# Group 1's conditioning weights move from the SP per-sample loads to Pool indirect gathers, with separate semaphores for group 1 and for groups 2 and 3

A Trainium2 kernel in raw Bass, reviewed for correctness before it was run.

## The reference

~~~python
import numpy as np
import jax
import jax.numpy as jnp
def _softmax(x, axis=-1):
    return jax.nn.softmax(x, axis=axis)
def _gelu(x):
    return jax.nn.gelu(x, approximate=True)
def _silu(x):
    return jax.nn.silu(x)
def _sigmoid(x):
    return jax.nn.sigmoid(x)
def _layernorm(x, axis=-1, eps=1e-05):
    m = jnp.mean(x, axis=axis, keepdims=True)
    v = jnp.var(x, axis=axis, keepdims=True)
    return (x - m) / jnp.sqrt(v + eps)
def _scatter_add(tgt, idx, src, axis=0):
    return tgt.at[idx].add(src)
def _segment_sum(src, seg, n):
    return jax.ops.segment_sum(src, seg, n)
kernel_name = 'mk_adaln_attn_ffn_d1_seqx_r8_a1fa77'
def setup_inputs(seed: int=0):
    np.random.seed(seed)
    _w = jnp.asarray
    def _rec_inputs():
        import jax
        import jax.numpy as jnp
        _rk = jax.random.key(seed)
        x = -7.109e-05 + 0.9999 * jax.random.normal(jax.random.fold_in(_rk, 1), (64, 32, 256), jnp.float32)
        _lenS = 32 - jax.random.randint(jax.random.fold_in(_rk, 7), (64,), 0, max(1, 32 // 4) + 1, jnp.int32)
        _lenS2 = 32 - jax.random.randint(jax.random.fold_in(_rk, 8), (64,), 0, max(1, 32 // 4) + 1, jnp.int32)
        itok_B_1_198 = jax.random.randint(jax.random.fold_in(_rk, 11), (64,), 1, 199, jnp.int32)
        itok_B_0_6 = jax.random.randint(jax.random.fold_in(_rk, 12), (64,), 0, 7, jnp.int32)
        return (x, itok_B_1_198, itok_B_0_6)
    x, itok_B_1_198, itok_B_0_6 = _rec_inputs()
    def _L0_cond_setup():
        import jax, jax.numpy as jnp
        import numpy as np
        B, C, T = (128, 32, 256)
        S, D = (200, 32)
        key = jax.random.key(seed)
        k1, k2, k3 = jax.random.split(key, 3)
        x = jax.random.normal(k1, (B, C, T), dtype=jnp.float32)
        conditions = jax.random.randint(k2, (B,), 0, S, dtype=jnp.int64)
        weights = jax.random.normal(k3, (S, C, D), dtype=jnp.float32) / jnp.sqrt(jnp.float32(C))
        return {'x': x, 'conditions': conditions, 'weights': weights}
    _L0_cond_all = _L0_cond_setup()
    _L0_cond_in = {k: v for k, v in _L0_cond_all.items() if k in ('weights',)}
    del _L0_cond_all
    def _L0_attn_setup():
        import jax, jax.numpy as jnp
        import numpy as np
        D_MODEL = 256
        D_INNER = 512
        LN_EPS = 1e-05
        key = jax.random.key(seed)
        k1, k2, k3, k4 = jax.random.split(key, 4)
        B, S = (2, 512)
        x = jax.random.normal(k1, (B, S, D_MODEL), dtype=jnp.float32)
        gamma = jnp.ones((D_MODEL,), dtype=jnp.float32)
        beta = jnp.zeros((D_MODEL,), dtype=jnp.float32)
        W_in = jax.random.normal(k2, (2 * D_INNER, D_MODEL), dtype=jnp.float32) * 0.02
        W_out = jax.random.normal(k3, (D_MODEL, D_INNER), dtype=jnp.float32) * 0.02
        dt_min, dt_max = (0.001, 0.1)
        dt = jax.random.uniform(k4, (D_INNER,), dtype=jnp.float32) * (dt_max - dt_min) + dt_min
        return {'x': x, 'gamma': gamma, 'beta': beta, 'W_in': W_in, 'W_out': W_out, 'dt': dt}
    _L0_attn_all = _L0_attn_setup()
    _L0_attn_in = {k: v for k, v in _L0_attn_all.items() if k in ('gamma', 'beta', 'W_in', 'W_out', 'dt')}
    del _L0_attn_all
    def _L0_cond2_setup():
        import jax, jax.numpy as jnp
        import numpy as np
        B, T, D_IN, D_OUT = (16, 256, 256, 256)
        N_ADAPTERS, RANK = (8, 16)
        key = jax.random.key(seed)
        k_x, k_w, k_a, k_b, k_s, k_idx = jax.random.split(key, 6)
        x = jax.random.normal(k_x, (B, T, D_IN), dtype=jnp.float32)
        W = jax.random.normal(k_w, (D_OUT, D_IN), dtype=jnp.float32) * (1.0 / np.sqrt(D_IN))
        A = jax.random.normal(k_a, (N_ADAPTERS, RANK, D_IN), dtype=jnp.float32) * 0.02
        Bm = jax.random.normal(k_b, (N_ADAPTERS, D_OUT, RANK), dtype=jnp.float32) * 0.02
        scalings = jnp.ones((N_ADAPTERS,), dtype=jnp.float32)
        adapter_idx = jax.random.randint(k_idx, (B,), 0, N_ADAPTERS, dtype=jnp.int32)
        return {'x': x, 'W': W, 'A': A, 'Bm': Bm, 'scalings': scalings, 'adapter_idx': adapter_idx}
    _L0_cond2_all = _L0_cond2_setup()
    _L0_cond2_in = {k: v for k, v in _L0_cond2_all.items() if k in ('W', 'A', 'Bm', 'scalings')}
    del _L0_cond2_all
    def _L0_ffn_setup():
        import jax, jax.numpy as jnp
        import numpy as np
        EPS = 1e-07
        def per_token_quant_int8(x, eps=EPS):
            absmax = jnp.max(jnp.abs(x), axis=-1, keepdims=True)
            scale = jnp.maximum(absmax, eps) / 127.0
            q = jnp.clip(jnp.round(x / scale), -128, 127).astype(jnp.int8)
            return (q, scale)
        key = jax.random.key(seed)
        k1, k2, k3, k4 = jax.random.split(key, 4)
        B, S, IN, OUT = (4, 512, 256, 256)
        x = jax.random.normal(k1, (B, S, IN), dtype=jnp.float32)
        weight = jax.random.randint(k2, (OUT, IN), -127, 128, dtype=jnp.int32).astype(jnp.int8)
        w_scale = jax.random.uniform(k3, (OUT, 1), dtype=jnp.float32) * 0.01 + 0.0001
        bias = jax.random.normal(k4, (OUT,), dtype=jnp.float32)
        return {'x': x, 'weight': weight, 'w_scale': w_scale, 'bias': bias}
    _L0_ffn_all = _L0_ffn_setup()
    _L0_ffn_in = {k: v for k, v in _L0_ffn_all.items() if k in ('weight', 'w_scale', 'bias')}
    del _L0_ffn_all
    return {'x': x, 'itok_B_1_198': itok_B_1_198, 'itok_B_0_6': itok_B_0_6, 'L0_cond_weights': _L0_cond_in['weights'], 'L0_attn_gamma': _L0_attn_in['gamma'], 'L0_attn_beta': _L0_attn_in['beta'], 'L0_attn_W_in': _L0_attn_in['W_in'], 'L0_attn_W_out': _L0_attn_in['W_out'], 'L0_attn_dt': _L0_attn_in['dt'], 'L0_cond2_W': _L0_cond2_in['W'], 'L0_cond2_A': _L0_cond2_in['A'], 'L0_cond2_Bm': _L0_cond2_in['Bm'], 'L0_cond2_scalings': _L0_cond2_in['scalings'], 'L0_ffn_weight': _L0_ffn_in['weight'], 'L0_ffn_w_scale': _L0_ffn_in['w_scale'], 'L0_ffn_bias': _L0_ffn_in['bias']}
def reference(x, itok_B_1_198, itok_B_0_6, L0_cond_weights, L0_attn_gamma, L0_attn_beta, L0_attn_W_in, L0_attn_W_out, L0_attn_dt, L0_cond2_W, L0_cond2_A, L0_cond2_Bm, L0_cond2_scalings, L0_ffn_weight, L0_ffn_w_scale, L0_ffn_bias):
    import jax
    import jax.numpy as jnp
    def _L0_cond_ref(x, conditions, weights):
        import jax, jax.numpy as jnp
        import numpy as np
        B, C, T = (128, 32, 256)
        S, D = (200, 32)
        w = weights[conditions]
        return jnp.einsum('bct,bcd->bdt', x, w)
    def _L0_attn_ref(x, gamma, beta, W_in, W_out, dt):
        import jax, jax.numpy as jnp
        import numpy as np
        D_MODEL = 256
        D_INNER = 512
        LN_EPS = 1e-05
        identity = x
        mu = jnp.mean(x, axis=-1, keepdims=True)
        var = jnp.mean(jnp.square(x - mu), axis=-1, keepdims=True)
        xn = (x - mu) * jax.lax.rsqrt(var + LN_EPS) * gamma + beta
        projected = jnp.einsum('bsd,ed->bse', xn, W_in)
        z, gate = jnp.split(projected, 2, axis=-1)
        z_gated = z * jax.nn.sigmoid(jnp.clip(z, -15.0, 15.0))
        dt_weights = jax.nn.softmax(-dt)
        z_temporal = z_gated * dt_weights
        output = z_temporal * jax.nn.silu(jnp.clip(gate, -15.0, 15.0))
        output = jnp.einsum('bse,de->bsd', output, W_out)
        return output + identity
    def _L0_cond2_ref(x, W, A, Bm, scalings, adapter_idx):
        import jax, jax.numpy as jnp
        import numpy as np
        B, T, D_IN, D_OUT = (16, 256, 256, 256)
        N_ADAPTERS, RANK = (8, 16)
        H = jnp.einsum('btd,od->bto', x, W)
        A_b = A[adapter_idx]
        B_b = Bm[adapter_idx]
        s_b = scalings[adapter_idx]
        xa = jnp.einsum('btd,brd->btr', x, A_b)
        delta = jnp.einsum('btr,bor->bto', xa, B_b)
        delta = jax.lax.stop_gradient(delta * s_b[:, None, None])
        return H + delta
    def _L0_ffn_ref(x, weight, w_scale, bias):
        import jax, jax.numpy as jnp
        import numpy as np
        EPS = 1e-07
        def per_token_quant_int8(x, eps=EPS):
            absmax = jnp.max(jnp.abs(x), axis=-1, keepdims=True)
            scale = jnp.maximum(absmax, eps) / 127.0
            q = jnp.clip(jnp.round(x / scale), -128, 127).astype(jnp.int8)
            return (q, scale)
        q, in_scale = per_token_quant_int8(x)
        acc = jnp.einsum('bsk,nk->bsn', q, weight, preferred_element_type=jnp.int32)
        out = acc.astype(jnp.float32) * in_scale * w_scale[:, 0] + bias
        return out.astype(jnp.float16)
    x = x + _L0_attn_ref(_L0_cond_ref(x, itok_B_1_198, L0_cond_weights), L0_attn_gamma, L0_attn_beta, L0_attn_W_in, L0_attn_W_out, L0_attn_dt)
    x = x + _L0_ffn_ref(_L0_cond2_ref(x, L0_cond2_W, L0_cond2_A, L0_cond2_Bm, L0_cond2_scalings, itok_B_0_6), L0_ffn_weight, L0_ffn_w_scale, L0_ffn_bias)
    return x
_drawn_inputs = setup_inputs
def setup_inputs(seed=0):
    import zlib
    import numpy as np
    out = dict(_drawn_inputs(seed))
    spreads = {'L0_attn_gamma': (1.0, 0.6), 'L0_attn_beta': (0.0, 2.0), 'L0_cond2_scalings': (1.0, 0.6)}
    factors = {'L0_attn_W_in': 8.0, 'L0_attn_W_out': 8.0, 'L0_attn_dt': 34.878}
    for name, (base, spread) in spreads.items():
        noise = np.random.default_rng([zlib.crc32(name.encode()), seed]).standard_normal(out[name].shape)
        drawn = base * np.exp(spread * noise) if base else spread * noise
        out[name] = jnp.asarray(drawn.astype(out[name].dtype))
    for name, factor in factors.items():
        out[name] = (out[name] * factor).astype(out[name].dtype)
    return out
~~~

## The kernel before

This version passed the check below.

~~~python
from contextlib import ExitStack
import numpy as np
import concourse.bass as bass
from concourse import mybir
P = 128
BATCH, CH, D = 64, 32, 256
ROWS = BATCH * CH
GROUPS = 4
TILES = ROWS // P // GROUPS
N = TILES * P
KD = D // P
INNER = 512
CHUNKS = INNER // P
PER_TILE = P // CH
ADAPTERS, RANK = 8, 16
STATES = 200
LN_EPS = 1e-5
Q_EPS = 1e-7
ROUND = 12582912.0
SIG_LO = float(1.0 / (1.0 + np.exp(15.0)))
SIG_HI = float(1.0 / (1.0 + np.exp(-15.0)))
F32 = mybir.dt.float32
F32R = mybir.dt.float32r
BF16 = mybir.dt.bfloat16
F16 = mybir.dt.float16
I32 = mybir.dt.int32
I8 = mybir.dt.int8
ALU = mybir.AluOpType
ACT = mybir.ActivationFunctionType
AX = mybir.AxisListType
def build(nc, t_in, out):
    ctx = ExitStack()
    with ctx:
        def sb(name, shape, dt=F32):
            return ctx.enter_context(nc.sbuf_tensor(name, shape, dt))
        def sem(name):
            return ctx.enter_context(nc.semaphore(name))
        xrow = sb("xrow", [P, GROUPS, TILES, D])
        cond = sb("cond", [P, GROUPS * TILES], I32)
        condf = sb("condf", [P, GROUPS * TILES])
        condi = sb("condi", [P, GROUPS * TILES], I32)
        widx = sb("widx", [P, GROUPS * TILES], I32)
        wcond = sb("wcond", [P, GROUPS * TILES, CH])
        wdiag = sb("wdiag", [P, TILES, P])
        adapt = sb("adapt", [P, BATCH], I32)
        adaptf = sb("adaptf", [P, BATCH])
        lmask = sb("lmask", [P, BATCH])
        cols = sb("cols", [P, 3])
        gb = sb("gb", [P, 2 * KD])
        ident = sb("ident", [P, P])
        identb = sb("identb", [P, P], BF16)
        roundb = sb("roundb", [P, 1])
        expo = sb("expo", [P, 2])
        lneps = sb("lneps", [P, 2])
        minus1 = sb("minus1", [P, 2])
        win = sb("win", [P, KD, 2 * INNER])
        win_hi = sb("win_hi", [P, KD, 2 * INNER], F32R)
        win_lo = sb("win_lo", [P, KD, 2 * INNER], F32R)
        wout = sb("wout", [P, CHUNKS, D])
        wout_hi = sb("wout_hi", [P, CHUNKS, D], F32R)
        wout_lo = sb("wout_lo", [P, CHUNKS, D], F32R)
        wc = sb("wc", [P, KD, D])
        wc_hi = sb("wc_hi", [P, KD, D], F32R)
        wc_lo = sb("wc_lo", [P, KD, D], F32R)
        la = sb("la", [P, KD, P])
        la_hi = sb("la_hi", [P, KD, P], F32R)
        la_lo = sb("la_lo", [P, KD, P], F32R)
        lb = sb("lb", [P, D])
        wq8 = sb("wq8", [P, KD, D // 4], I32)
        wqb = sb("wqb", [P, KD, D], BF16)
        wscale = sb("wscale", [P, D])
        fbias = sb("fbias", [P, D])
        dtrow = sb("dtrow", [P, INNER])
        dtcol = sb("dtcol", [P, CHUNKS])
        dtmin = sb("dtmin", [P, 1])
        dtexp = sb("dtexp", [P, INNER])
        dtsum = sb("dtsum", [P, 1])
        dtinv = sb("dtinv", [P, 1])
        dtw = sb("dtw", [P, CHUNKS])
        stats = sb("stats", [P, TILES, 6])
        meanvar = sb("meanvar", [P, TILES, 2])
        vareps = sb("vareps", [P, TILES])
        rstd = sb("rstd", [P, TILES])
        negmean = sb("negmean", [P, TILES])
        shift = sb("shift", [P, TILES])
        sigtest = sb("sigtest", [P, 1])
        xn = sb("xn", [P, TILES, D])
        xnt = sb("xnt", [P, KD, N])
        xnt_hi = sb("xnt_hi", [P, KD, N], F32R)
        xnt_lo = sb("xnt_lo", [P, KD, N], F32R)
        gclip = sb("gclip", [P, 2, N])
        gsig = sb("gsig", [P, 2, N])
        zsig = sb("zsig", [P, 2, N])
        gsilu = sb("gsilu", [P, 2, N])
        zsilu = sb("zsilu", [P, 2, N])
        o = sb("o", [P, 2, N])
        o_hi = sb("o_hi", [P, CHUNKS, N], F32R)
        o_lo = sb("o_lo", [P, CHUNKS, N], F32R)
        x1 = sb("x1", [P, TILES, D])
        x1t_hi = sb("x1t_hi", [P, KD, N], F32R)
        x1t_lo = sb("x1t_lo", [P, KD, N], F32R)
        xam = sb("xam", [P, N])
        ymax = sb("ymax", [P, TILES])
        yscale = sb("yscale", [P, TILES])
        yinv = sb("yinv", [P, TILES])
        qf = sb("qf", [P, TILES, D])
        qb = sb("qb", [P, TILES, D], BF16)
        qt = sb("qt", [P, KD, N], BF16)
        f1 = sb("f1", [P, TILES, D])
        f16 = sb("f16", [P, TILES, D], F16)
        ps_gz = [ctx.enter_context(nc.psum_tensor(f"ps_gz{k}", [P, N], F32)) for k in range(3)]
        ps_o = ctx.enter_context(nc.psum_tensor("ps_o", [P, TILES, D], F32))
        ps_head = ctx.enter_context(nc.psum_tensor("ps_head", [P, 2, D], F32))
        ps_tail = [ctx.enter_context(nc.psum_tensor(f"ps_tail{k}", [P, 2, D], F32)) for k in range(2)]
        def gate_bank(c):
            return ps_gz[2 * c % 3]
        def z_bank(c):
            return ps_gz[(2 * c + 1) % 3]
        def head_bank(s, b):
            return ps_tail[b] if isinstance(s, int) and s == 0 else ps_head
        def flat(bank):
            return bank[:, :, :].rearrange("p a b -> p (a b)")
        in_cond, in_cols, in_adapt = sem("in_cond"), sem("in_cols"), sem("in_adapt")
        in_ident, in_gb, in_win, in_wout = sem("in_ident"), sem("in_gb"), sem("in_win"), sem("in_wout")
        in_dtrow, in_dtcol, in_wc, in_la = sem("in_dtrow"), sem("in_dtcol"), sem("in_wc"), sem("in_la")
        in_lb, in_wq, in_wscale, in_fbias = sem("in_lb"), sem("in_wq"), sem("in_wscale"), sem("in_fbias")
        in_x = sem("in_x")
        in_wcond0 = [sem(f"in_wcond0_{t}") for t in range(TILES)]
        in_wcond = sem("in_wcond")
        out_done = sem("out_done")
        idx_f, idx_done, cond_done, zeroed, consts = (
            sem("idx_f"), sem("idx_done"), sem("cond_done"), sem("zeroed"), sem("consts"))
        dt_min, dt_exp, dt_inv, dt_w = sem("dt_min"), sem("dt_exp"), sem("dt_inv"), sem("dt_w")
        wout_scaled, hi_w, lo_w, mask_f, mask_done = (
            sem("wout_scaled"), sem("hi_w"), sem("lo_w"), sem("mask_f"), sem("mask_done"))
        wq_done, idb_done = sem("wq_done"), sem("idb_done")
        diag_first, diag_done, h_ps, st_done, mv_done = (
            sem("diag_first"), sem("diag_done"), sem("h_ps"), sem("st_done"), sem("mv_done"))
        ve_done, std_done, rstd_done, xn_done = sem("ve_done"), sem("std_done"), sem("rstd_done"), sem("xn_done")
        xnt_ps, xnt_done, xnhi_done, xnlo_done = (
            sem("xnt_ps"), sem("xnt_done"), sem("xnhi_done"), sem("xnlo_done"))
        g_ps, z_ps, gclip_done, gsig_done = sem("g_ps"), sem("z_ps"), sem("gclip_done"), sem("gsig_done")
        zsig_done, zheld_done, gsilu_done = sem("zsig_done"), sem("zheld_done"), sem("gsilu_done")
        zsilu_done, o_done, ohi_done, olo_done, wout_ps = (
            sem("zsilu_done"), sem("o_done"), sem("ohi_done"), sem("olo_done"), sem("wout_ps"))
        sum_done, x1_done, x1kept_done, x1t_ps, x1hi_done, x1lo_done = (
            sem("sum_done"), sem("x1_done"), sem("x1kept_done"), sem("x1t_ps"), sem("x1hi_done"), sem("x1lo_done"))
        xa_ps, xam_done, y_ps, ymax_done = sem("xa_ps"), sem("xam_done"), sem("y_ps"), sem("ymax_done")
        yscale_done, yinv_done, qf_done, qb_done = (
            sem("yscale_done"), sem("yinv_done"), sem("qf_done"), sem("qb_done"))
        qt_ps, qt_done, f_ps, f1_done = sem("qt_ps"), sem("qt_done"), sem("f_ps"), sem("f1_done")
        f16_done, out_ready = sem("f16_done"), sem("out_ready")
        x_dram = t_in["x"].rearrange("(s t p) d -> s p t d", s=GROUPS, p=P)
        out_dram = out.rearrange("(s t p) d -> s p t d", s=GROUPS, p=P)
        def steady(turn, eng):
            turn(0)
            with eng.Fori(1, GROUPS - 1) as i:
                turn(i)
            turn(GROUPS - 1)
            turn(GROUPS)
        def first(i):
            return isinstance(i, int) and i == 0
        def last_gated(i):
            return isinstance(i, int) and i == GROUPS - 1
        def drained(i):
            return isinstance(i, int) and i == GROUPS
        def after(eng, s, value):
            if not (isinstance(value, int) and value <= 0):
                eng.wait_ge(s, value)
        block = ctx.enter_context(nc.Block())
        @block.sync
        def _(sp):
            sp.dma_start(cond[:, :], t_in["cond"]).then_inc(in_cond, 16)
            sp.dma_start(cols[:, :], t_in["cols"]).then_inc(in_cols, 16)
            sp.dma_start(xrow[:, 0], x_dram[0]).then_inc(in_x, 16)
            sp.dma_start(ident[:, :], t_in["ident"]).then_inc(in_ident, 16)
            sp.dma_start(dtrow[:, :], t_in["dt"].rearrange("(a d) -> a d", a=1).broadcast_to([P, INNER]))\
                .then_inc(in_dtrow, 16)
            sp.dma_start(wout[:, :, :], t_in["wout"]).then_inc(in_wout, 16)
            sp.wait_ge(in_x, 16)
            sp.dma_start(xrow[:, 1], x_dram[1]).then_inc(in_x, 16)
            sp.dma_start(wc[:, :, :], t_in["wc"]).then_inc(in_wc, 16)
            sp.dma_start(wq8[:, :, :], t_in["wq"]).then_inc(in_wq, 16)
            sp.dma_start(wscale[:, :], t_in["wscale"].rearrange("(a d) -> a d", a=1).broadcast_to([P, D]))\
                .then_inc(in_wscale, 16)
            sp.dma_start(fbias[:, :], t_in["fbias"].rearrange("(a d) -> a d", a=1).broadcast_to([P, D]))\
                .then_inc(in_fbias, 16)
            table = t_in["wcond"].rearrange("(n c) d -> n c d", c=CH)
            sp.wait_ge(cond_done, 1)
            states = condi[:, :].rearrange("p (t o) -> p t o", o=1)
            with sp.Fori(TILES, GROUPS * TILES) as t:
                for j in range(PER_TILE):
                    part = slice(j * CH, (j + 1) * CH)
                    state = sp.value_load(states[j * CH:j * CH + 1, t, :], min_val=0, max_val=STATES - 1)
                    sp.dma_start(wcond[part, t, :], table[state]).then_inc(in_wcond, 16)
            for s in range(2, GROUPS):
                sp.wait_ge(in_x, 16 * s)
                sp.dma_start(xrow[:, s], x_dram[s]).then_inc(in_x, 16)
            with sp.Fori(0, GROUPS) as s:
                for b in range(2):
                    sp.wait_ge(out_ready, 2 * s + b + 1)
                    sp.dma_start(out_dram[s][:, 2 * b:2 * b + 2, :],
                                 xrow[:, s, 2 * b:2 * b + 2, :]).then_inc(out_done, 16)
            sp.wait_ge(out_done, 16 * 2 * GROUPS)
        @block.tensor
        def _(pe):
            mm = nc.tensor.matmul
            def split_mm(dst, stat, mov, start, stop, **kw):
                mm(dst, stat[0], mov[0], start=start, stop=False, **kw)
                mm(dst, stat[0], mov[1], start=False, stop=False, **kw)
                return mm(dst, stat[1], mov[0], start=False, stop=stop, **kw)
            def mix(s, b):
                if b == 0:
                    pe.wait_ge(in_x, 16 * (s + 1))
                if first(s):
                    pe.wait_ge(diag_first, b + 1)
                elif b == 0:
                    pe.wait_ge(diag_done, s)
                else:
                    pe.wait_ge(xn_done, 2 * s + 1)
                for t in range(2 * b, 2 * b + 2):
                    last = mm(head_bank(s, b)[:, t % 2, :], wdiag[:, t, :], xrow[:, s, t, :],
                              start=True, stop=True)
                last.then_inc(h_ps, 1)
            def xn_transpose(s, k):
                if k == 0:
                    pe.wait_ge(xn_done, 2 * s + 2)
                elif not first(s):
                    pe.wait_ge(xnt_done, 2 * s + 1)
                dst = flat(head_bank(s, k))
                for t in range(TILES):
                    last = nc.tensor.transpose(dst[:, t * P:(t + 1) * P], xn[:, t, k * P:(k + 1) * P],
                                               ident[:, :])
                last.then_inc(xnt_ps, 1)
            def w_in(s, c):
                n = CHUNKS * s + c
                for gate in (True, False):
                    bank, col = (gate_bank(c), INNER + c * P) if gate else (z_bank(c), c * P)
                    if gate:
                        free, value = ((gclip_done, n), (zsilu_done, n - 1), (zsilu_done, n - 1),
                                       (zsilu_done, n - 1))[c]
                    else:
                        free, value = ((zsilu_done, n), (gclip_done, n), (gclip_done, n), (gclip_done, n))[c]
                    after(pe, free, value)
                    for k in range(KD):
                        if c == 0 and gate:
                            pe.wait_ge(xnlo_done, 2 * s + k + 1)
                        last = split_mm(bank[:, :], (win_hi[:, k, col:col + P], win_lo[:, k, col:col + P]),
                                        (xnt_hi[:, k, :], xnt_lo[:, k, :]), k == 0, k == KD - 1)
                    last.then_inc(g_ps if gate else z_ps, 1)
            def w_out(s, c):
                pe.wait_ge(olo_done, CHUNKS * s + c + 1)
                for t in range(TILES):
                    if c == 0 and t % 2 == 0:
                        after(pe, x1_done, 2 * (s - 1) + t // 2 + 1)
                    rows = slice(t * P, (t + 1) * P)
                    last = split_mm(ps_o[:, t, :], (o_hi[:, c, rows], o_lo[:, c, rows]),
                                    (wout_hi[:, c, :], wout_lo[:, c, :]),
                                    c == 0 and t % 2 == 0, c == CHUNKS - 1, skip_group_check=True)
                    if c == CHUNKS - 1 and t % 2 == 1:
                        last.then_inc(sum_done, 1)
                if c < CHUNKS - 1:
                    last.then_inc(wout_ps, 1)
            def x1_transpose(s, b):
                pe.wait_ge(x1_done, 2 * s + b + 1)
                for k in range(KD):
                    for t in range(2 * b, 2 * b + 2):
                        last = nc.tensor.transpose(ps_tail[b][:, k, t % 2 * P:(t % 2 + 1) * P],
                                                   x1[:, t, k * P:(k + 1) * P], ident[:, :])
                last.then_inc(x1t_ps, 1)
            def lora_a(s, b):
                half = slice(b * N // 2, (b + 1) * N // 2)
                pe.wait_ge(x1lo_done, 2 * s + b + 1)
                for k in range(KD):
                    last = split_mm(ps_tail[b][:, 0, :], (la_hi[:, k, :], la_lo[:, k, :]),
                                    (x1t_hi[:, k, half], x1t_lo[:, k, half]), k == 0, k == KD - 1)
                last.then_inc(xa_ps, 1)
            def project(s, b):
                pe.wait_ge(xam_done, 2 * s + b + 1)
                for t in range(2 * b, 2 * b + 2):
                    rows = slice(t * P, (t + 1) * P)
                    dst = ps_tail[b][:, t % 2, :]
                    for k in range(KD):
                        split_mm(dst, (x1t_hi[:, k, rows], x1t_lo[:, k, rows]),
                                 (wc_hi[:, k, :], wc_lo[:, k, :]), k == 0, False)
                    last = mm(dst, xam[:, rows], lb[:, :], start=False, stop=True)
                last.then_inc(y_ps, 1)
            def q_transpose(s, b):
                pe.wait_ge(qb_done, 2 * s + b + 1)
                dst = ps_tail[b][:, 0, :].bitcast(BF16)
                for k in range(KD):
                    for t in range(2 * b, 2 * b + 2):
                        at = k * 2 * P + t % 2 * P
                        last = nc.tensor.transpose(dst[:, at:at + P], qb[:, t, k * P:(k + 1) * P], identb[:, :])
                last.then_inc(qt_ps, 1)
            def ffn(s, b):
                pe.wait_ge(qt_done, 2 * s + b + 1)
                for t in range(2 * b, 2 * b + 2):
                    for k in range(KD):
                        last = mm(ps_tail[b][:, t % 2, :], qt[:, k, t * P:(t + 1) * P], wqb[:, k, :],
                                  start=(k == 0), stop=(k == KD - 1))
                last.then_inc(f_ps, 1)
            def turn(i):
                s = i - 1
                tail, gated, head = not first(i), not drained(i), not (last_gated(i) or drained(i))
                if gated:
                    w_in(i, 0)
                if head:
                    mix(i + 1, 0)
                if tail:
                    w_out(s, 3)
                if gated:
                    w_in(i, 1)
                if tail:
                    x1_transpose(s, 0)
                    x1_transpose(s, 1)
                if gated:
                    if first(i):
                        pe.wait_ge(lo_w, 2)
                    w_out(i, 0)
                if tail:
                    lora_a(s, 0)
                    lora_a(s, 1)
                if head:
                    mix(i + 1, 1)
                if gated:
                    w_in(i, 2)
                if tail:
                    project(s, 0)
                if head:
                    xn_transpose(i + 1, 0)
                if gated:
                    w_out(i, 1)
                if head:
                    xn_transpose(i + 1, 1)
                if tail:
                    project(s, 1)
                if gated:
                    w_in(i, 3)
                if tail:
                    q_transpose(s, 0)
                if gated:
                    w_out(i, 2)
                if tail:
                    q_transpose(s, 1)
                    ffn(s, 0)
                    ffn(s, 1)
                if first(i):
                    pe.wait_ge(lo_w, 4)
                    pe.wait_ge(in_lb, 16)
                    pe.wait_ge(wq_done, 1)
                    pe.wait_ge(idb_done, 1)
            mix(0, 0)
            mix(0, 1)
            pe.wait_ge(in_ident, 16)
            xn_transpose(0, 0)
            xn_transpose(0, 1)
            pe.wait_ge(lo_w, 1)
            steady(turn, pe)
        @block.vector
        def _(dve):
            def diagonal(s, j):
                w = wcond[:, :, :].rearrange("p (s t) d -> p s t d", t=TILES)
                part = slice(j * CH, (j + 1) * CH)
                return nc.vector.tensor_copy(wdiag[part, :, part], w[part, s, :, :])
            def head_stats(s, b):
                two = slice(2 * b, 2 * b + 2)
                dve.wait_ge(h_ps, 2 * s + b + 1)
                for t in range(2 * b, 2 * b + 2):
                    last = nc.vector.bn_stats(stats[:, t, :], head_bank(s, b)[:, t % 2, :])
                last.then_inc(st_done, 1)
                dve.wait_ge(st_done, 2 * s + b + 1)
                nc.vector.tensor_tensor(xrow[:, s, two, :], head_bank(s, b)[:, :, :], xrow[:, s, two, :],
                                        ALU.add)
                for t in range(2 * b, 2 * b + 2):
                    last = nc.vector.bn_aggr(meanvar[:, t, :], stats[:, t, :])
                last.then_inc(mv_done, 1)
            def xn_low(s, k):
                dve.wait_ge(xnhi_done, 2 * s + k + 1)
                nc.vector.tensor_tensor(xnt_lo[:, k, :], xnt[:, k, :], xnt_hi[:, k, :].bitcast(F32),
                                        ALU.subtract).then_inc(xnlo_done, 1)
            def gate_clip(s, c):
                dve.wait_ge(g_ps, CHUNKS * s + c + 1)
                after(dve, gsilu_done, CHUNKS * s + c - 1)
                nc.vector.tensor_scalar(gclip[:, c % 2, :], gate_bank(c)[:, :], 15.0, -15.0,
                                        ALU.min, ALU.max).then_inc(gclip_done, 1)
            def z_silu(s, c):
                n = CHUNKS * s + c + 1
                dve.wait_ge(zsig_done, n)
                nc.vector.tensor_scalar(zsig[:, c % 2, :], zsig[:, c % 2, :], SIG_HI, SIG_LO,
                                        ALU.min, ALU.max).then_inc(zheld_done, 1)
                dve.wait_ge(zheld_done, n)
                nc.vector.tensor_tensor(zsilu[:, c % 2, :], z_bank(c)[:, :], zsig[:, c % 2, :],
                                        ALU.mult).then_inc(zsilu_done, 1)
            def combine(s, c):
                n = CHUNKS * s + c + 1
                dve.wait_ge(zsilu_done, n)
                dve.wait_ge(gsilu_done, n)
                after(dve, olo_done, n - 2)
                nc.vector.tensor_tensor(o[:, c % 2, :], zsilu[:, c % 2, :], gsilu[:, c % 2, :],
                                        ALU.mult).then_inc(o_done, 1)
            def residual(s, b):
                two = slice(2 * b, 2 * b + 2)
                dve.wait_ge(sum_done, 2 * s + b + 1)
                nc.vector.tensor_tensor(x1[:, two, :], ps_o[:, two, :], xrow[:, s, two, :],
                                        ALU.add).then_inc(x1_done, 1)
            def x1_low(s, b):
                half = slice(b * N // 2, (b + 1) * N // 2)
                dve.wait_ge(x1hi_done, 2 * s + b + 1)
                nc.vector.tensor_tensor(x1t_lo[:, :, half], ps_tail[b][:, :, :],
                                        x1t_hi[:, :, half].bitcast(F32), ALU.subtract).then_inc(x1lo_done, 1)
            def lora_mask(s, b):
                per = TILES * PER_TILE // 2
                half = slice(b * N // 2, (b + 1) * N // 2)
                dve.wait_ge(xa_ps, 2 * s + b + 1)
                m = lmask[:, :].rearrange("p (s b) -> p s b", b=2 * per)[:, s, b * per:(b + 1) * per]
                nc.vector.tensor_tensor(
                    xam[:, half].rearrange("p (b c) -> p b c", c=CH),
                    ps_tail[b][:, 0, :].rearrange("p (b c) -> p b c", c=CH),
                    m.rearrange("p (b o) -> p b o", o=1).broadcast_to([P, per, CH]),
                    ALU.mult).then_inc(xam_done, 1)
            def row_scale(s, b):
                n = 2 * s + b + 1
                two = slice(2 * b, 2 * b + 2)
                dve.wait_ge(y_ps, n)
                nc.vector.tensor_reduce(ymax[:, two], ps_tail[b][:, :, :], AX.X, ALU.max,
                                        apply_absolute_value=True).then_inc(ymax_done, 1)
                dve.wait_ge(ymax_done, n)
                nc.vector.tensor_scalar(yscale[:, two], ymax[:, two], Q_EPS, 1.0 / 127.0,
                                        ALU.max, ALU.mult).then_inc(yscale_done, 1)
                dve.wait_ge(yscale_done, n)
                nc.vector.reciprocal(yinv[:, two], yscale[:, two]).then_inc(yinv_done, 1)
            def q_cast(s, b):
                two = slice(2 * b, 2 * b + 2)
                dve.wait_ge(qf_done, 2 * s + b + 1)
                nc.vector.tensor_scalar(qb[:, two, :], qf[:, two, :], ROUND, None,
                                        ALU.subtract).then_inc(qb_done, 1)
            def rescale(s, b):
                dve.wait_ge(f_ps, 2 * s + b + 1)
                if last_gated(s):
                    dve.wait_ge(f16_done, 2 * s + b - 1)
                for t in range(2 * b, 2 * b + 2):
                    last = nc.vector.scalar_tensor_tensor(
                        out=f1[:, t, :], in0=ps_tail[b][:, t % 2, :], scalar=yscale[:, t:t + 1],
                        in1=wscale[:, :], op0=ALU.mult, op1=ALU.mult)
                last.then_inc(f1_done, 1)
            def low_weights(n, lo, w, hi):
                dve.wait_ge(hi_w, n)
                nc.vector.tensor_tensor(lo[:, :, :], w[:, :, :], hi[:, :, :].bitcast(F32),
                                        ALU.subtract).then_inc(lo_w, 1)
            nc.vector.memset(wdiag[:, :, :], 0.0).then_inc(zeroed, 1)
            nc.vector.memset(expo[:, :], -0.5).then_inc(consts, 1)
            nc.vector.memset(lneps[:, :], LN_EPS).then_inc(consts, 1)
            nc.vector.memset(minus1[:, :], -1.0).then_inc(consts, 1)
            nc.vector.memset(roundb[:, :], ROUND).then_inc(consts, 1)
            dve.wait_ge(in_cond, 16)
            nc.vector.tensor_scalar(condf[:, :], cond[:, :], 0, STATES - 1, ALU.max, ALU.min).then_inc(idx_f, 1)
            dve.wait_ge(idx_f, 1)
            dve.wait_ge(in_cols, 16)
            nc.vector.tensor_scalar(widx[:, :], condf[:, :], float(CH), cols[:, 0:1],
                                    ALU.mult, ALU.add).then_inc(idx_done, 1)
            nc.vector.tensor_copy(condi[:, :], condf[:, :]).then_inc(cond_done, 1)
            dve.wait_ge(zeroed, 1)
            for t in range(TILES):
                dve.wait_ge(in_wcond0[t], 16)
                for j in range(PER_TILE):
                    part = slice(j * CH, (j + 1) * CH)
                    last = nc.vector.tensor_copy(wdiag[part, t, part], wcond[part, t, :])
                if t % 2:
                    last.then_inc(diag_first, 1)
            head_stats(0, 0)
            head_stats(0, 1)
            low_weights(1, win_lo, win, win_hi)
            dve.wait_ge(in_dtrow, 16)
            nc.vector.tensor_reduce(dtmin[:, :], dtrow[:, :], AX.X, ALU.min).then_inc(dt_min, 1)
            xn_low(0, 0)
            xn_low(0, 1)
            dve.wait_ge(dt_exp, 2)
            nc.vector.reciprocal(dtinv[:, :], dtsum[:, :]).then_inc(dt_inv, 1)
            dve.wait_ge(dt_inv, 1)
            nc.vector.tensor_scalar(dtw[:, :], dtcol[:, :], dtinv[:, 0:1], None, ALU.mult).then_inc(dt_w, 1)
            dve.wait_ge(dt_w, 1)
            dve.wait_ge(in_wout, 16)
            for c in range(CHUNKS):
                last = nc.vector.tensor_scalar(wout[:, c, :], wout[:, c, :], dtw[:, c:c + 1], None, ALU.mult)
            last.then_inc(wout_scaled, 1)
            def tail_weights():
                low_weights(3, wc_lo, wc, wc_hi)
                low_weights(4, la_lo, la, la_hi)
                dve.wait_ge(in_adapt, 16)
                nc.vector.tensor_copy(adaptf[:, :], adapt[:, :]).then_inc(mask_f, 1)
                dve.wait_ge(mask_f, 1)
                nc.vector.tensor_scalar(lmask[:, :], adaptf[:, :], cols[:, 1:2], cols[:, 2:3],
                                        ALU.is_equal, ALU.mult).then_inc(mask_done, 1)
                dve.wait_ge(mask_done, 1)
                nc.vector.tensor_copy(identb[:, :], ident[:, :]).then_inc(idb_done, 1)
                dve.wait_ge(in_wq, 16)
                nc.vector.tensor_copy(wqb[:, :, :].rearrange("p k d -> p (k d)"),
                                      wq8[:, :, :].rearrange("p k w -> p (k w)").bitcast(I8)).then_inc(wq_done, 1)
                dve.wait_ge(in_wscale, 16)
            def turn(i):
                s = i - 1
                tail, gated, head = not first(i), not drained(i), not (last_gated(i) or drained(i))
                if head:
                    if first(i):
                        dve.wait_ge(in_wcond, 16 * BATCH * (GROUPS - 1) // GROUPS)
                    for j in range(PER_TILE):
                        last = diagonal(i + 1, j)
                    last.then_inc(diag_done, 1)
                if gated:
                    gate_clip(i, 0)
                    if first(i):
                        low_weights(2, wout_lo, wout, wout_hi)
                    z_silu(i, 0)
                if head:
                    head_stats(i + 1, 0)
                if gated:
                    combine(i, 0)
                if tail:
                    residual(s, 0)
                    residual(s, 1)
                if gated:
                    gate_clip(i, 1)
                if tail:
                    x1_low(s, 0)
                    x1_low(s, 1)
                if gated:
                    z_silu(i, 1)
                    combine(i, 1)
                if tail:
                    lora_mask(s, 0)
                    lora_mask(s, 1)
                if first(i):
                    tail_weights()
                if head:
                    head_stats(i + 1, 1)
                if gated:
                    gate_clip(i, 2)
                    z_silu(i, 2)
                    combine(i, 2)
                if tail:
                    row_scale(s, 0)
                    q_cast(s, 0)
                    row_scale(s, 1)
                if gated:
                    gate_clip(i, 3)
                if tail:
                    q_cast(s, 1)
                if gated:
                    z_silu(i, 3)
                    combine(i, 3)
                if head:
                    xn_low(i + 1, 0)
                    xn_low(i + 1, 1)
                if tail:
                    rescale(s, 0)
                    rescale(s, 1)
            steady(turn, dve)
        @block.scalar
        def _(act):
            def normalise(s, b):
                act.wait_ge(rstd_done, 2 * s + b + 1)
                for t in range(2 * b, 2 * b + 2):
                    last = nc.scalar.activation(xn[:, t, :], head_bank(s, b)[:, t % 2, :], ACT.Identity,
                                                bias=shift[:, t:t + 1], scale=rstd[:, t:t + 1])
                last.then_inc(xn_done, 1)
            def xn_affine(s, k):
                act.wait_ge(xnt_ps, 2 * s + k + 1)
                after(act, xnlo_done, 2 * s + k - 1)
                nc.scalar.activation(xnt[:, k, :], flat(head_bank(s, k)), ACT.Identity,
                                     bias=gb[:, KD + k:KD + k + 1], scale=gb[:, k:k + 1]).then_inc(xnt_done, 1)
            def xn_high(s, k):
                act.wait_ge(xnt_done, 2 * s + k + 1)
                after(act, z_ps, CHUNKS * s)
                nc.scalar.copy(xnt_hi[:, k, :], xnt[:, k, :]).then_inc(xnhi_done, 1)
            def gate_sigmoid(s, c):
                n = CHUNKS * s + c + 1
                act.wait_ge(gclip_done, n)
                after(act, gsilu_done, n - 2)
                nc.scalar.activation(gsig[:, c % 2, :], gclip[:, c % 2, :], ACT.Sigmoid).then_inc(gsig_done, 1)
            def z_sigmoid(s, c):
                n = CHUNKS * s + c + 1
                act.wait_ge(z_ps, n)
                after(act, zsilu_done, n - 2)
                nc.scalar.activation(zsig[:, c % 2, :], z_bank(c)[:, :], ACT.Sigmoid).then_inc(zsig_done, 1)
            def o_high(s, c):
                act.wait_ge(o_done, CHUNKS * s + c + 1)
                if c < CHUNKS - 1:
                    after(act, wout_ps, (CHUNKS - 1) * (s - 1) + c + 1)
                else:
                    after(act, sum_done, 2 * s)
                nc.scalar.copy(o_hi[:, c, :], o[:, c % 2, :]).then_inc(ohi_done, 1)
            def x1_keep(s, b):
                two = slice(2 * b, 2 * b + 2)
                act.wait_ge(x1_done, 2 * s + b + 1)
                nc.scalar.copy(xrow[:, s, two, :], x1[:, two, :]).then_inc(x1kept_done, 1)
            def x1_high(s, b):
                half = slice(b * N // 2, (b + 1) * N // 2)
                act.wait_ge(x1t_ps, 2 * s + b + 1)
                nc.scalar.copy(x1t_hi[:, :, half], ps_tail[b][:, :, :]).then_inc(x1hi_done, 1)
            def q_round(s, b):
                act.wait_ge(yinv_done, 2 * s + b + 1)
                for t in range(2 * b, 2 * b + 2):
                    last = nc.scalar.activation(qf[:, t, :], ps_tail[b][:, t % 2, :], ACT.Identity,
                                                bias=roundb[:, 0:1], scale=yinv[:, t:t + 1])
                last.then_inc(qf_done, 1)
            def q_copy(s, b):
                half = slice(b * N // 2, (b + 1) * N // 2)
                act.wait_ge(qt_ps, 2 * s + b + 1)
                nc.scalar.copy(qt[:, :, half], ps_tail[b][:, 0, :].bitcast(BF16)
                               .rearrange("p (k n) -> p k n", k=KD)).then_inc(qt_done, 1)
            act.dma_start(gb[:, :], t_in["gb"]).then_inc(in_gb, 16)
            act.dma_start(dtcol[:, :], t_in["dtcol"]).then_inc(in_dtcol, 16)
            act.dma_start(win[:, :, :], t_in["win"]).then_inc(in_win, 16)
            act.dma_start(la[:, :, :], t_in["la"]).then_inc(in_la, 16)
            act.dma_start(lb[:, :], t_in["lb"]).then_inc(in_lb, 16)
            act.dma_start(adapt[:, :], t_in["adapt"]).then_inc(in_adapt, 16)
            act.wait_ge(in_win, 16)
            nc.scalar.copy(win_hi[:, :, :], win[:, :, :]).then_inc(hi_w, 1)
            act.wait_ge(in_gb, 16)
            normalise(0, 0)
            normalise(0, 1)
            for k in range(KD):
                xn_affine(0, k)
                xn_high(0, k)
            act.wait_ge(dt_min, 1)
            act.wait_ge(in_dtcol, 16)
            nc.scalar.activation(dtexp[:, :], dtrow[:, :], ACT.Exp, bias=dtmin[:, 0:1], scale=-1.0,
                                 accum_out=dtsum[:, 0:1]).then_inc(dt_exp, 1)
            nc.scalar.activation(dtcol[:, :], dtcol[:, :], ACT.Exp, bias=dtmin[:, 0:1],
                                 scale=-1.0).then_inc(dt_exp, 1)
            act.wait_ge(consts, 4)
            nc.scalar.activation(sigtest[:, :], expo[:, 0:1], ACT.Sigmoid)
            def turn(i):
                s = i - 1
                tail, gated, head = not first(i), not drained(i), not (last_gated(i) or drained(i))
                if gated:
                    gate_sigmoid(i, 0)
                    z_sigmoid(i, 0)
                if first(i):
                    act.wait_ge(wout_scaled, 1)
                    nc.scalar.copy(wout_hi[:, :, :], wout[:, :, :]).then_inc(hi_w, 1)
                if gated:
                    o_high(i, 0)
                if head:
                    normalise(i + 1, 0)
                if tail:
                    x1_keep(s, 0)
                    x1_keep(s, 1)
                if gated:
                    gate_sigmoid(i, 1)
                if tail:
                    x1_high(s, 0)
                    x1_high(s, 1)
                if gated:
                    z_sigmoid(i, 1)
                    o_high(i, 1)
                if first(i):
                    act.wait_ge(in_wc, 16)
                    nc.scalar.copy(wc_hi[:, :, :], wc[:, :, :]).then_inc(hi_w, 1)
                    act.wait_ge(in_la, 16)
                    nc.scalar.copy(la_hi[:, :, :], la[:, :, :]).then_inc(hi_w, 1)
                if head:
                    normalise(i + 1, 1)
                if gated:
                    gate_sigmoid(i, 2)
                    z_sigmoid(i, 2)
                    o_high(i, 2)
                if tail:
                    q_round(s, 0)
                if head:
                    xn_affine(i + 1, 0)
                    xn_affine(i + 1, 1)
                if tail:
                    q_round(s, 1)
                if gated:
                    gate_sigmoid(i, 3)
                    z_sigmoid(i, 3)
                if tail:
                    q_copy(s, 0)
                if gated:
                    o_high(i, 3)
                if head:
                    xn_high(i + 1, 0)
                    xn_high(i + 1, 1)
                if tail:
                    q_copy(s, 1)
            steady(turn, act)
        @block.gpsimd
        def _(pool):
            def inverse_std(s, b):
                n = 2 * s + b + 1
                two = slice(2 * b, 2 * b + 2)
                pool.wait_ge(mv_done, n)
                nc.gpsimd.tensor_tensor(vareps[:, two], meanvar[:, two, 1], lneps[:, :],
                                        ALU.add).then_inc(ve_done, 1)
                nc.gpsimd.tensor_tensor(negmean[:, two], meanvar[:, two, 0], minus1[:, :],
                                        ALU.mult).then_inc(ve_done, 1)
                pool.wait_ge(ve_done, 2 * n)
                nc.gpsimd.tensor_tensor(rstd[:, two], vareps[:, two], expo[:, :], ALU.pow).then_inc(std_done, 1)
                pool.wait_ge(std_done, n)
                nc.gpsimd.tensor_tensor(shift[:, two], negmean[:, two], rstd[:, two],
                                        ALU.mult).then_inc(rstd_done, 1)
            def gate_silu(s, c):
                n = CHUNKS * s + c + 1
                pool.wait_ge(gsig_done, n)
                after(pool, o_done, n - 2)
                nc.gpsimd.tensor_tensor(gsilu[:, c % 2, :], gclip[:, c % 2, :], gsig[:, c % 2, :],
                                        ALU.mult).then_inc(gsilu_done, 1)
            def o_low(s, c):
                pool.wait_ge(ohi_done, CHUNKS * s + c + 1)
                nc.gpsimd.tensor_tensor(o_lo[:, c, :], o[:, c % 2, :], o_hi[:, c, :].bitcast(F32),
                                        ALU.subtract).then_inc(olo_done, 1)
            def finish(s, b):
                n = 2 * s + b + 1
                two = slice(2 * b, 2 * b + 2)
                pool.wait_ge(f1_done, n)
                nc.gpsimd.tensor_tensor(
                    f16[:, two, :], f1[:, two, :],
                    fbias[:, :].rearrange("p (o d) -> p o d", o=1).broadcast_to([P, 2, D]),
                    ALU.add).then_inc(f16_done, 1)
                pool.wait_ge(f16_done, n)
                pool.wait_ge(x1kept_done, n)
                nc.gpsimd.tensor_tensor(xrow[:, s, two, :], xrow[:, s, two, :], f16[:, two, :],
                                        ALU.add).then_inc(out_ready, 1)
            pool.wait_ge(idx_done, 1)
            for t in range(TILES):
                nc.gpsimd.indirect_dma_start(
                    wcond[:, t, :], None, t_in["wcond"], bass.IndirectOffsetOnAxis(ap=widx[:, t:t + 1], axis=0))\
                    .then_inc(in_wcond0[t], 16)
            for t in range(TILES):
                pool.wait_ge(in_wcond0[t], 16)
            pool.wait_ge(consts, 4)
            inverse_std(0, 0)
            inverse_std(0, 1)
            pool.wait_ge(in_fbias, 16)
            def front(i, finished):
                gate_silu(i, 0)
                if finished is not None:
                    finish(finished, 0)
                o_low(i, 0)
                if finished is not None:
                    finish(finished, 1)
            def rest(i):
                head = not last_gated(i)
                if head:
                    inverse_std(i + 1, 0)
                gate_silu(i, 1)
                o_low(i, 1)
                if head:
                    inverse_std(i + 1, 1)
                for c in range(2, CHUNKS):
                    gate_silu(i, c)
                    o_low(i, c)
            front(0, None)
            rest(0)
            front(1, None)
            with pool.Fori(1, GROUPS - 1) as i:
                rest(i)
                front(i + 1, i - 1)
            rest(GROUPS - 1)
            for s in (GROUPS - 2, GROUPS - 1):
                for b in range(2):
                    finish(s, b)
def kernel(x, itok_B_1_198, itok_B_0_6, L0_cond_weights, L0_attn_gamma, L0_attn_beta, L0_attn_W_in,
           L0_attn_W_out, L0_attn_dt, L0_cond2_W, L0_cond2_A, L0_cond2_Bm, L0_cond2_scalings,
           L0_ffn_weight, L0_ffn_w_scale, L0_ffn_bias):
    import concourse.bacc as bacc
    from concourse.bass_utils import run_bass_kernel_spmd
    def chunked(w):
        w = np.asarray(w)
        return np.ascontiguousarray(w.reshape(-1, P, w.shape[1]).transpose(1, 0, 2))
    part = np.arange(P)
    cols = np.empty((P, 3), np.float32)
    cols[:, 0] = part % CH
    cols[:, 1] = part // RANK
    cols[:, 2] = np.repeat(np.asarray(L0_cond2_scalings), RANK)
    gb = np.concatenate([np.asarray(v).reshape(KD, P).T for v in (L0_attn_gamma, L0_attn_beta)], axis=1)
    data = {
        "x": np.asarray(x).reshape(ROWS, D),
        "cond": np.repeat(np.asarray(itok_B_1_198).reshape(-1, PER_TILE).T, CH, axis=0),
        "adapt": np.tile(np.asarray(itok_B_0_6).reshape(1, BATCH), (P, 1)),
        "wcond": np.asarray(L0_cond_weights).reshape(STATES * CH, CH),
        "cols": cols,
        "gb": gb,
        "ident": np.eye(P, dtype=np.float32),
        "win": chunked(np.asarray(L0_attn_W_in).T),
        "wout": chunked(np.asarray(L0_attn_W_out).T),
        "dt": np.asarray(L0_attn_dt),
        "dtcol": np.asarray(L0_attn_dt).reshape(CHUNKS, P).T,
        "wc": chunked(np.asarray(L0_cond2_W).T),
        "la": chunked(np.asarray(L0_cond2_A).reshape(ADAPTERS * RANK, D).T),
        "lb": np.asarray(L0_cond2_Bm).transpose(0, 2, 1).reshape(ADAPTERS * RANK, D),
        "wq": chunked(np.asarray(L0_ffn_weight).T).view(np.int32),
        "wscale": np.asarray(L0_ffn_w_scale).reshape(D),
        "fbias": np.asarray(L0_ffn_bias),
    }
    nc = bacc.Bacc("TRN2", target_bir_lowering=False, num_devices=1)
    arrays, aps = {}, {}
    for name, a in data.items():
        a = np.ascontiguousarray(a)
        arrays[f"in_{name}"] = a
        aps[name] = nc.dram_tensor(f"in_{name}", a.shape, mybir.dt.from_np(a.dtype), kind="ExternalInput").ap()
    out = nc.dram_tensor("out", (ROWS, D), F32, kind="ExternalOutput").ap()
    build(nc, aps, out)
    result = run_bass_kernel_spmd(nc, [arrays], core_ids=[0])
    return result.results[0]["out"].reshape(BATCH, CH, D)
~~~

## The change

The first turn should no longer stall on all 48 small SP loads before it builds the block-diagonal weights of group 1. Group 1's four tiles are fetched by four GpSimd indirect gathers, issued once group 0's inverse standard deviations are done and counted on `in_wcond1`. SP keeps only groups 2 and 3 in its register-driven loop. The Vector engine waits for that remainder at the end of turn 0, just before the loop that first reads it.

~~~diff
--- before.py
+++ after.py
@@ -125,9 +125,9 @@
         in_dtrow, in_dtcol, in_wc, in_la = sem("in_dtrow"), sem("in_dtcol"), sem("in_wc"), sem("in_la")
         in_lb, in_wq, in_wscale, in_fbias = sem("in_lb"), sem("in_wq"), sem("in_wscale"), sem("in_fbias")
         in_x = sem("in_x")
         in_wcond0 = [sem(f"in_wcond0_{t}") for t in range(TILES)]
-        in_wcond = sem("in_wcond")
+        in_wcond1, in_wcond = sem("in_wcond1"), sem("in_wcond")
         out_done = sem("out_done")
         idx_f, idx_done, cond_done, zeroed, consts = (
             sem("idx_f"), sem("idx_done"), sem("cond_done"), sem("zeroed"), sem("consts"))
         dt_min, dt_exp, dt_inv, dt_w = sem("dt_min"), sem("dt_exp"), sem("dt_inv"), sem("dt_w")
@@ -187,9 +187,9 @@
                 .then_inc(in_fbias, 16)
             table = t_in["wcond"].rearrange("(n c) d -> n c d", c=CH)
             sp.wait_ge(cond_done, 1)
             states = condi[:, :].rearrange("p (t o) -> p t o", o=1)
-            with sp.Fori(TILES, GROUPS * TILES) as t:
+            with sp.Fori(2 * TILES, GROUPS * TILES) as t:
                 for j in range(PER_TILE):
                     part = slice(j * CH, (j + 1) * CH)
                     state = sp.value_load(states[j * CH:j * CH + 1, t, :], min_val=0, max_val=STATES - 1)
                     sp.dma_start(wcond[part, t, :], table[state]).then_inc(in_wcond, 16)
@@ -502,9 +502,9 @@
                 s = i - 1
                 tail, gated, head = not first(i), not drained(i), not (last_gated(i) or drained(i))
                 if head:
                     if first(i):
-                        dve.wait_ge(in_wcond, 16 * BATCH * (GROUPS - 1) // GROUPS)
+                        dve.wait_ge(in_wcond1, 16 * TILES)
                     for j in range(PER_TILE):
                         last = diagonal(i + 1, j)
                     last.then_inc(diag_done, 1)
                 if gated:
@@ -551,8 +551,10 @@
                     combine(i, 3)
                 if head:
                     xn_low(i + 1, 0)
                     xn_low(i + 1, 1)
+                if first(i):
+                    dve.wait_ge(in_wcond, 16 * (GROUPS - 2) * TILES * PER_TILE)
                 if tail:
                     rescale(s, 0)
                     rescale(s, 1)
             steady(turn, dve)
@@ -732,8 +734,13 @@
                 pool.wait_ge(in_wcond0[t], 16)
             pool.wait_ge(consts, 4)
             inverse_std(0, 0)
             inverse_std(0, 1)
+            for t in range(TILES, 2 * TILES):
+                nc.gpsimd.indirect_dma_start(
+                    wcond[:, t, :], None, t_in["wcond"], bass.IndirectOffsetOnAxis(ap=widx[:, t:t + 1], axis=0))\
+                    .then_inc(in_wcond1, 16)
+            pool.wait_ge(in_wcond1, 16 * TILES)
             pool.wait_ge(in_fbias, 16)
             def front(i, finished):
                 gate_silu(i, 0)
                 if finished is not None:
~~~

## The check

The check is the build for the chip, then a run in the instruction-level simulator with its race detector on. The run must end, and the outputs must be finite and agree with the reference within bounds. The ways it can end:

A. it passes
B. a data race: two accesses to the same memory (SBUF, PSUM or DRAM) that nothing orders, a PSUM bank conflict among them
C. a semaphore race: a wait that different increments can meet, or an increment or clear that is not ordered with a wait and can change what the wait sees
D. deadlock or hang: instructions wait on each other for ever, whether the build finds the cycle, the simulator stops, or the run times out
E. NaN or inf turns up in an output or on the way
F. wrong values: finite, but they differ from the reference by more than the check allows
G. a read of memory that was never written or still holds another tile's data, or an access out of bounds
H. the build refuses the kernel: no space, an operand or instruction that the hardware rules do not allow, or a check of the builder such as low-precision accumulation
I. the chip stops the program with an error

## The review, before the run

**Counts on `in_wcond`.** SP now runs `sp.Fori(2 * TILES, GROUPS * TILES)`, so t goes from 8 to 15. That is 8 trips of 4 loads, 32 DMAs and 512 increments. The Vector wait is `16 * (GROUPS - 2) * TILES * PER_TILE` = 16·2·4·4 = 512. It asks for the full total, so no subset of completions can meet it.

**Counts on `in_wcond1`.** `range(TILES, 2 * TILES)` issues four gathers of 16, which makes 64. Both waiters, Pool and Vector, ask for `16 * TILES` = 64, again the full total. Four DMAs in flight share one semaphore, but nobody waits on a partial value. Group 0 needs partial waits and keeps its four `in_wcond0` semaphores.

**Who reads `wcond`, and when.**
- Tiles 0–3: unchanged, read after `in_wcond0[t]`.
- Tiles 4–7: `diagonal(1, j)` in turn 0 reads `w[part, 1, :, :]`, after `dve.wait_ge(in_wcond1, 16 * TILES)`.
- Tiles 8–15: `diagonal(i + 1, j)` for i = 1, 2 inside the Fori reads s = 2 and 3. The 512 wait stands at the end of `turn(0)` in program order, before the loop. i = 3 has `head` false.
- The SP writes to tiles 8–15 may be in flight while Vector reads tiles 4–7. The bytes are disjoint. The earlier version had the same overlap between SP's dynamic writes and the group 0 reads, and it passed.

**Contents and indices.** `widx` is computed for all 16 columns in one instruction, and Pool waited `idx_done` before the first gathers. Row p of column t is `32·state + p % 32`, at most 199·32 + 31 = 6399 in a 6400-row table. SP's `table[state]` placed in partitions 32j to 32j+31 gives the same rows, so the gathers reproduce the old layout. Every tile of `wcond` is still written exactly once.

**Deadlock.** Pool issues the new gathers after `inverse_std(0, 1)`, which needs `mv_done` ≥ 2. Vector raises that in `head_stats(0, 1)`, well before its `in_wcond1` wait. The chain `rstd_done` → `normalise` → `xn_transpose` → `xn_low(0, k)` needs only what Pool did before the gathers. Pool then waits on its own DMAs and on `in_fbias`, which SP issues before its `cond_done` wait. SP's weight loop depends on nothing later than `cond_done`, so the 512 wait always ends. The x loads for groups 2 and 3 also follow without help from Vector.

**Ordering that the old early wait might have supplied by accident.** Vector used to pass all SP weight loads before turn 0's work. Other SP-loaded buffers have their own paths:
- `xrow[:, 1]`: PE's `in_x` ≥ 32, then `h_ps`.
- `wc`: ACT's `in_wc`, then `hi_w`.
- `wq8`, `wscale`, `wout`, `dtrow`: direct Vector waits.
- `ident`: PE's `in_ident`, then `xnt_ps`, then `xnhi_done`.
- `fbias`: Pool's direct wait.

Nothing leaned on the removed wait.

**`wdiag` reuse.** Group 1's diagonals overwrite group 0's only after `head_stats(0, 1)` saw `h_ps` ≥ 2, so both `mix(0, b)` calls have finished. Later groups are ordered as before. The zeros off the diagonal blocks are untouched.

**Build limits.** One semaphore is added to about 83 named ones, against the 256 on the core that the Trainium skill's overview page gives, of which some are reserved. No SBUF or PSUM is added. The gather has the same form as the accepted group 0 gather. PE already ends its first turn with waits directly before its Fori, so the new Vector wait there has a precedent.

**PSUM and numerics.** No bank, matmul flag or arithmetic changes.

The least trusted place is the late `in_wcond` wait: had any group 2 or 3 reader run in turn 0, it could have read unwritten bytes. The only `diagonal` call in that turn is for group 1.

Chances: A 95%, B 1.5%, C 1%, D 0.8%, E 0.2%, F 0.5%, G 0.5%, H 0.4%, I 0.1%.

Forecast: A.

## The result

The version passed the check.

## Which parts matter

Each of these was run through the same check:

- the change without its part at lines 506 to 506 (from `dve.wait_ge(in_wcond, 16 * BATCH * (GROUPS - 1) // GROUPS)`) of the kernel before: deadlocked ("DeadlockException: Deadlock detected! / simulate(): machine quiescent with 73 timeline(s) still parked — deadlock: /   core 0 I-1383: parked on SemWait { wait: SyncWait { sync_type: semaphore, id: 154, ant_name: Some("gclip_done"), wait_mode: sem_ge_imm, wait_value: Some(1), wait_reg: None }, receive_overhead_ns: 8 }")
- the change without its part at lines 736 to 736 (from `pool.wait_ge(in_fbias, 16)`) of the kernel before: deadlocked ("DeadlockException: Deadlock detected! / simulate(): machine quiescent with 73 timeline(s) still parked — deadlock: /   core 0 I-1383: parked on SemWait { wait: SyncWait { sync_type: semaphore, id: 154, ant_name: Some("gclip_done"), wait_mode: sem_ge_imm, wait_value: Some(1), wait_reg: None }, receive_overhead_ns: 8 }")

## Why

**One count, changed on both sides.** SP's loop now runs `sp.Fori(2 * TILES, GROUPS * TILES)`, which is 8 trips of 4 loads, so `in_wcond` ends at 512. The old Vector wait asked for `16 * BATCH * (GROUPS - 1) // GROUPS`, which is 16·64·3/4 = 768.

The run that left out the part at line 506 kept that 768, and it deadlocked. Vector stands at this wait at the head of `turn(0)`, before `gate_clip(0, 0)`, whose increment is the first on `gclip_done`. The reported wait is `gclip_done` ≥ 1. By code order that fits ACT at `gate_sigmoid(0, 0)`. PE also has a wait for that value, in `w_in(0, 1)`, but it stops earlier, at `mix(1, 0)` on `diag_done` ≥ 1. So the parked line names a victim, and the holder is Vector's wait that can never be met.

**The new semaphore needs its producer.** Four gathers over `range(TILES, 2 * TILES)` bring `in_wcond1` to 64, and Vector waits for `16 * TILES` = 64. The run without the Pool part at line 736 has no increment on `in_wcond1` at all. Vector stops at the same spot before `gate_clip(0, 0)`, and the tool prints the same parked `gclip_done` wait.

**Position of the gathers on Pool.** They stand before `front(0, None)`. `gate_silu(0, 0)` in there waits `gsig_done` ≥ 1, which ACT raises only after `gclip_done` ≥ 1, which Vector raises only after its `in_wcond1` wait. Gathers placed after that call would close a cycle (not run). They stand after `inverse_std(0, 1)`, which needs `mv_done` ≥ 2. Vector raises that in `head_stats(0, 1)`, ahead of its `in_wcond1` wait, so no cycle arises where they are.

**Groups 2 and 3.** `diagonal(i + 1, j)` first reads tile 8 when i is 1, inside the Fori. `dve.wait_ge(in_wcond, 16 * (GROUPS - 2) * TILES * PER_TILE)` is the last Vector instruction of `turn(0)`, because `tail` is false there. It asks for the full 512, so it covers both later groups with one wait. SP's loop needs only `cond_done` and earlier DMAs, so this wait always ends. Without it, nothing would order the SP writes of tiles 8 to 11 before Vector's reads (not run).

**Contents.** `widx` is computed for all 16 columns by one instruction and is never rewritten. Pool waits `idx_done` before the first gather. Row p takes table row 32·state + p % 32, as SP's `table[state]` did. Had the SP range stayed at `TILES`, SP and Pool would both write tiles 4 to 7 with nothing between them, and 512 would be a partial total of 768 (not run).

**What the evidence does not settle.** The late wait, the SP range and Pool's own `in_wcond1` wait were not left out one by one. No timing is shown, so whether the first turn became shorter is open.

## On a chip

The pass leaves open whether the earlier start appears in time on a chip: the Trainium skill's SBUF page says that GpSimd descriptor generation is held off while the Vector engine holds the shared port pair, and these gathers now run beside Vector work. For correctness the code waits for full semaphore totals, which by the skill's DMA page is the point at which all data has landed. No chip run is shown.

## The review in hindsight

The forecast was right. The step that decided it was the arithmetic: 8 trips of 4 loads give 512 against a wait of 512, and four gathers give 64 against 64. The runs with a part left out bear out that these numbers matter: a stale 768 or a missing producer stops the kernel.

The deadlock paragraph was also sound. It placed `inverse_std(0, 1)` and its `mv_done` source before Vector's `in_wcond1` wait. It did not mention the neighbouring constraint, that the gathers must come before `front(0, None)`, but the code satisfies it.

The place it trusted least, the late `in_wcond` wait, was closed by code order: the only `diagonal` call in turn 0 is for group 1. No run shown tests that wait by itself.

## What to carry to other kernels

When some DMAs of a stream move to another queue and semaphore, recount every wait on the old semaphore: a total that was right before becomes one that is never reached, and the run with the old wait kept deadlocked. Give the new semaphore's producer and its waiter the same check, since a wait with no producer stopped the kernel in the same way. A deadlock report may name a wait downstream of the cause, so walk back in code order to the wait that cannot be met.
